# A change to a kernel

A Trainium2 kernel in raw Bass. Each change is traced through the code before it is run; then its result is given, and at the end why.

## The kernel

This version passes the check below. Parts that the changes do not touch are left out, as marked.

~~~python
import concourse.bass as bass
from concourse import mybir
from contextlib import ExitStack
def flamingo_gated_layer(
    nc: bass.Bass,
    x: bass.AP,
    ctx_img: bass.AP,
    g_xattn: bass.AP,
    g_ffn: bass.AP,
    Wq: bass.AP,
    bq: bass.AP,
    Wk: bass.AP,
# ... lines 13 to 22 left out
):
# ... lines 24 to 28 left out
    P = 128
    B, S, D = x.shape
    LKV, DI = ctx_img.shape[1], ctx_img.shape[2]
    H = 16
    DK = D // H
    SCALE = float(DK) ** -0.5
    E, NCH, _, WCOLS = w_moe.shape
# ... lines 36 to 40 left out
    KD = D // P
    KI = DI // P
    HG = H // KD
    TB = 2 * P
    NB = T // TB
    NBB = NB // B
# ... lines 47 to 49 left out
    ROW = D + 8
# ... lines 51 to 54 left out
    with ExitStack() as whole:
        def sem(name):
            return whole.enter_context(nc.semaphore(name))
        stepped = {name: sem(f"stepped_{name}") for name in ("pool", "dve", "sp")}
# ... lines 59 to 61 left out
        ident = whole.enter_context(nc.sbuf_tensor("ident", [P, P], fp32))
        counts = whole.enter_context(nc.sbuf_tensor("counts", [1, E], i32))
        staged = whole.enter_context(nc.sbuf_tensor("staged", [P, 2 * H * LKV], fp32))
        early_hi, early_lo = (whole.enter_context(nc.sbuf_tensor(f"early_{h}", [P, KD, HG * LKV], f32r)) for h in ("hi", "lo"))
        later_hi, later_lo = (whole.enter_context(nc.sbuf_tensor(f"later_{h}", [P, H, P], f32r)) for h in ("hi", "lo"))
        bank = [whole.enter_context(nc.psum_tensor(f"bank{i}", [P, 512], fp32)) for i in range(8)]
# ... lines 68 to 72 left out
        raw_loaded = [sem(f"raw_loaded{i}") for i in range(2)]
        w_hi, w_lo = sem("w_hi"), sem("w_lo")
# ... lines 75 to 85 left out
        with ExitStack() as stage:
            def sb(name, shape, dt=fp32):
                return stage.enter_context(nc.sbuf_tensor(name, shape, dt))
# ... lines 89 to 94 left out
            gates = sb("gates", [P, 2])
            bqT = sb("bqT", [P, KD])
            bkT = sb("bkT", [P, KD])
            bv_row = sb("bv_row", [1, D])
            gamma_b = sb("gamma_b", [P, D])
            beta_b = sb("beta_b", [P, D])
            gbo_b = sb("gbo_b", [P, D])
            rwT = sb("rwT", [P, KD, E])
            wq_hi, wq_lo = (sb(f"wq_{h}", [P, KD, D], f32r) for h in ("hi", "lo"))
            wo_hi, wo_lo = (sb(f"wo_{h}", [P, KD, D], f32r) for h in ("hi", "lo"))
            k_hi, k_lo = ([t] + [sb(f"k_{h}{b}", [P, KD, HG * LKV], f32r) for b in range(1, B)]
# ... lines 106 to 110 left out
            probs = staged[:, :].rearrange("p (a h t) -> p a h t", a=2, h=H)
            pT = sb("pT", [P, H, TB])
            aT_hi, aT_lo = (sb(f"aT_{h}", [P, KD, TB], f32r) for h in ("hi", "lo"))
            xres = sb("xres", [P, 2, D])
            row = sb("row", [P, 2, ROW])
# ... lines 116 to 132 left out
            onehot = sb("onehot", [P, 2, TOPK, E])
            chosen = sb("chosen", [P, 2, E])
            before = sb("before", [P, 2, E])
            prod = sb("prod", [P, 2, TOPK, E])
            pos = sb("pos", [P, 2, TOPK])
# ... lines 138 to 149 stand in the diff
            shift1_mean, shift1_ready = sem("shift1_mean"), sem("shift1_ready")
            x_ready, x_hi, x_lo = sem("x_ready"), sem("x_hi"), sem("x_lo")
            q_ready, q_hi, q_lo = sem("q_ready"), sem("q_hi"), sem("q_lo")
            s_ready, max_ready, exp_done = sem("s_ready"), sem("max_ready"), sem("exp_done")
            rs_ready, pn_ready = sem("rs_ready"), sem("pn_ready")
            pt_ready, pt_first, pt_second = sem("pt_ready"), sem("pt_first"), sem("pt_second")
            v_ready, a_hi, a_lo = sem("v_ready"), sem("a_hi"), sem("a_lo")
            xb_ready, o_ready, x1_ready = sem("xb_ready"), sem("o_ready"), sem("x1_ready")
            stats2_ready, var2_ready, rstd2_ready, row_ready = (
                sem(n) for n in ("stats2_ready", "var2_ready", "rstd2_ready", "row_ready"))
            n_ready, xnT_ready = sem("n_ready"), sem("xnT_ready")
            l_ready, logits_ready, gap_ready, e1_ready = (
                sem(n) for n in ("l_ready", "logits_ready", "gap_ready", "e1_ready"))
            chosen_ready, c_ready, c_read, slot_ready, scattered = (
                sem(n) for n in ("chosen_ready", "c_ready", "c_read", "slot_ready", "scattered"))
            sums_ready, counts_ready = sem("sums_ready"), sem("counts_ready")
# ... lines 166 to 174 stand in the diff
            V_BANK = [bank[4], bank[4]]
            O_BANK = bank[6:8]
            N_BANK = [bank[6], bank[5]]
            L_BANK = C_BANK = bank[5]
            LAST = NB - 1
            is_last = lambda blk: isinstance(blk, int) and blk == LAST
            v_bank = lambda blk, i: (bank[4], bank[1])[i] if is_last(blk) else V_BANK[i]
            o_bank = lambda blk, a: bank[2 + a] if is_last(blk) else O_BANK[a]
            n_bank = lambda blk, a: bank[a] if is_last(blk) else N_BANK[a]
            l_bank = lambda blk: bank[4] if is_last(blk) else L_BANK
            res_of = lambda blk: xin if is_last(blk) else xres
# ... lines 186 to 191 stand in the diff
                with eng.Fori(3, NBB) as n:
                    step(n, 0, 0)
                step(NBB, 1, 0)
                with eng.Fori(NBB + 1, NB - 2) as n:
# ... lines 196 to 198 left out
            def has(n, ahead):
                return not isinstance(n, int) or 0 <= n + ahead < NB
            with nc.Block(no_gpsimd_drain=True) as block:
                @block.sync
                def _(sp):
                    def load_xin(blk):
                        sp.dma_start(xin[:, :, :], x_tok[bass.ds(blk * TB, TB), :].rearrange("(a p) d -> p a d", p=P))\
                          .then_inc(xin_loaded, 16)
                    def load_xres(blk):
# ... lines 208 to 237 stand in the diff
                    def fill(part, parts=(0, 10, 22, 34, FILLS)):
                        for i in range(parts[part], parts[part + 1]):
                            sp.dma_start(flat[:, i * 2 * ROW:(i + 1) * 2 * ROW], zeros[:, :]).then_inc(zero_filled, 16)
                    fill(0)
                    def step(n, b_s, b_v):
                        if has(n, 2):
                            sp.wait_ge(x_ready, 2 * (n + 1) + 2)
                            load_xin(n + 2)
                        if isinstance(n, int) and n < 3:
                            fill(n + 1)
                        if is_last(n):
                            sp.wait_ge(x_ready, 2 * NB)
                            load_xin(LAST)
                        if has(n, -2) and has(n, -1):
                            wait_apart(sp, "sp", x1_stored, 16 * (n - 1))
                            sp.wait_ge(row_ready, 2 * (n - 2) + 2)
                            load_xres(n - 1)
                        if has(n, -1):
                            sp.wait_ge(x1_ready, 2 * (n - 1) + 2)
                            sp.dma_start(out_tok[bass.ds((n - 1) * TB, TB), :].rearrange("(a p) d -> p a d", p=P),
                                         xres[:, :, :]).then_inc(x1_stored, 16)
                    steps(sp, step)
                    sp.wait_ge(pt_ready, 2 * KD * NB)
                    sp.dma_start(raw[0], w_moe[0:1, 0, :, :].rearrange("e p w -> (e p) w")).then_inc(raw_loaded[0], 16)
                    sp.wait_ge(x1_ready, 2 * NB)
                    sp.dma_start(out_tok[LAST * TB:NB * TB, :].rearrange("(a p) d -> p a d", p=P), xin[:, :, :])\
                      .then_inc(x1_stored, 16)
                    sp.wait_ge(x1_stored, 16 * NB)
                @block.gpsimd
                def _(pool):
                    nc.gpsimd.memset(zeros[:, :], 0.0).then_inc(consts_ready, 1)
# ... lines 269 to 272 left out
                    nc.gpsimd.memset(before[:, 0, :], 0.0).then_inc(cleared, 1)
                    pool.wait_ge(cleared, 1)
# ... lines 275 to 280 left out
                    nc.gpsimd.iota(tok_count[:, :], pattern=[[-P, 2]], base=T, channel_multiplier=-1,
                                   allow_small_or_imprecise_dtypes=True).then_inc(consts_ready, 1)
                    def rstd_x(blk):
                        wait_apart(pool, "pool", stats1_ready, blk + 1)
                        nc.gpsimd.tensor_scalar_add(var1[:, :], mv1[:, :, 1], EPS).then_inc(var1_ready, 1)
                        pool.wait_ge(var1_ready, blk + 1)
                        nc.gpsimd.tensor_tensor(rstd1[:, :], var1[:, :], neg_half[:, :], ALU.pow)\
                          .then_inc(rstd1_ready, 1)
                        pool.wait_ge(rstd1_ready, blk + 1)
# ... lines 290 to 299 stand in the diff
                        nc.gpsimd.tensor_tensor(probs[:, :, heads, :], probs[:, :, heads, :],
                                                rsums[:, :, heads].unsqueeze(3).to_broadcast([P, 2, HG, LKV]),
                                                ALU.mult).then_inc(pn_ready, 1)
                    def rstd_x1(blk):
                        wait_apart(pool, "pool", stats2_ready, blk + 1)
                        nc.gpsimd.tensor_scalar(var2[:, :], mv2[:, :, 1], 1.0 + EPS, EPS * EPS,
                                                ALU.mult, ALU.add).then_inc(var2_ready, 1)
                        pool.wait_ge(var2_ready, blk + 1)
                        nc.gpsimd.tensor_tensor(rstd2[:, :], var2[:, :], neg_half[:, :], ALU.pow)\
# ... lines 309 to 315 stand in the diff
                            pool.wait_ge(xres_loaded, 16 * blk + 16)
                        res = res_of(blk)
                        nc.gpsimd.tensor_tensor(res[:, :, :], res[:, :, :],
                                                gbo_b[:, :].unsqueeze(1).to_broadcast([P, 2, D]),
                                                ALU.add).then_inc(xb_ready, 1)
                    def scatter(blk):
                        wait_apart(pool, "pool", slot_ready, blk + 1)
                        if isinstance(blk, int) and blk == 0:
                            pool.wait_ge(zero_filled, 16 * (E * CAP // P // 2))
                        for a in range(2):
                            for k in range(TOPK):
                                nc.gpsimd.indirect_dma_start(
# ... lines 328 to 330 left out
                                    bounds_check=E * CAP - 1, oob_is_err=False).then_inc(scattered, 16)
                    pool.wait_ge(xn_ready, 2)
                    rstd_x(1)
                    def step(n, b_s, b_v):
# ... lines 335 to 341 left out
                            rstd_x(n + 2)
                        if has(n, 0):
                            norm(n, 1)
                        if has(n, -1):
# ... lines 346 to 351 stand in the diff
                    norm(LAST, KD - 1)
                    rstd_x1(LAST - 1)
                    scatter(LAST - 2)
                    add_bias(LAST)
                    for a in range(2):
                        wait_apart(pool, "pool", stats2_ready, LAST + a + 1)
                        nc.gpsimd.tensor_scalar(var2[:, a:a + 1], mv2[:, a, 1:2], 1.0 + EPS, EPS * EPS,
                                                ALU.mult, ALU.add).then_inc(var2_ready, 1)
                        pool.wait_ge(var2_ready, LAST + a + 1)
                        nc.gpsimd.tensor_tensor(rstd2[:, a:a + 1], var2[:, a:a + 1], neg_half[:, a:a + 1], ALU.pow)                          .then_inc(rstd2_ready, 1)
                    scatter(LAST - 1)
                    scatter(LAST)
# ... lines 364 to 372 stand in the diff
                            nc.scalar.copy(xT_hi[:, 2 * i:2 * i + 2, :],
                                           X_BANK[i][:, :].rearrange("p (k t) -> p k t", k=2)).then_inc(x_hi, 1)
                    def q_halves(blk, i):
                        act.wait_ge(q_ready, 2 * blk + i + 1)
                        for m in (2 * i, 2 * i + 1):
                            nc.scalar.activation(qT_hi[:, m, :], Q_BANK[i][:, (m % 2) * TB:(m % 2 + 1) * TB],
                                                 ACT.Identity, bias=bqT[:, m:m + 1]).then_inc(q_hi, 1)
                    def exps(blk, idx):
# ... lines 381 to 384 left out
                        for hh in range(HG):
                            h = HG * g + hh
                            ins = nc.scalar.activation(probs[:, t, h, :], S_BANK[t][:, hh * LKV:(hh + 1) * LKV], ACT.Exp,
                                                       bias=neg_max[:, t, h:h + 1], accum_out=sums[:, t, h:h + 1])
                        ins.then_inc(exp_done, 1)
                    def pT_first(blk, g):
                        act.wait_ge(pt_ready, 2 * KD * blk + 2 * g + 1)
                        nc.scalar.copy(pT[:, HG * g:HG * (g + 1), 0:P],
                                       PT_BANK[0][:, :].rearrange("p (h t) -> p h t", h=HG)).then_inc(pt_first, 1)
# ... lines 394 to 397 left out
                    def norm_x(blk):
                        act.wait_ge(shift1_ready, blk + 1)
                        for a in range(2):
                            nc.scalar.activation(xin[:, a, :], xin[:, a, :], ACT.Identity, bias=shift1[:, a:a + 1],
                                                 scale=rstd1[:, a:a + 1]).then_inc(xn_ready, 1)
                    def rows_T(blk):
                        for a in range(2):
                            act.wait_ge(n_ready, 2 * blk + a + 1)
                            nc.scalar.copy(xnT[:, a, :, :], n_bank(blk, a)[:, :].rearrange("p (k t) -> p k t", k=KD))\
                              .then_inc(xnT_ready, 1)
                    def second_exp(blk):
                        act.wait_ge(gap_ready, blk + 1)
# ... lines 410 to 435 stand in the diff
                            if has(n, -1):
                                pT_first(n - 1, 1)
                            if has(n, 0):
# ... lines 439 to 448 stand in the diff
                            exps(n, 2)
                            exps(n, 3)
                        if has(n, -1):
# ... lines 452 to 475 left out
                    for i in range(NU):
                        nc.scalar.copy(unit(w12_hi, w3_hi, 0, i), raw_unit(0, i)).then_inc(w_hi, 1)
# ... lines 478 to 480 left out
                def _(dve):
# ... lines 482 to 491 left out
                    def stats_x(blk):
                        dve.wait_ge(xin_loaded, 16 * blk + 16)
                        for a in range(2):
                            nc.vector.bn_stats(bn1[:, a, :], xin[:, a, :]).then_inc(stats1_done, 1)
                        wait_apart(dve, "dve", stats1_done, 2 * blk + 2)
                        for a in range(2):
                            ins = nc.vector.bn_aggr(mv1[:, a, :], bn1[:, a, :])
                        ins.then_inc(stats1_ready, 1)
                    def x_rest(blk):
                        for i in range(2):
                            dve.wait_ge(x_hi, 2 * blk + i + 1)
                            nc.vector.tensor_tensor(xT_lo[:, 2 * i:2 * i + 2, :],
                                                    X_BANK[i][:, :].rearrange("p (k t) -> p k t", k=2),
                                                    xT_hi[:, 2 * i:2 * i + 2, :].bitcast(fp32), ALU.subtract)\
                              .then_inc(x_lo, 1)
                    def q_rest(blk, i):
                        dve.wait_ge(q_hi, KD * blk + 2 * i + 2)
                        for m in (2 * i, 2 * i + 1):
                            nc.vector.scalar_tensor_tensor(
# ... lines 511 to 555 stand in the diff
                        nc.vector.tensor_reduce(neg_max[:, t, HG * g:HG * (g + 1)],
                                                S_BANK[t][:, :].rearrange("p (h t) -> p h t", h=HG),
                                                AX.X, ALU.max, negate=True).then_inc(max_ready, 1)
                    def recips(blk, g):
                        heads = slice(HG * g, HG * (g + 1))
                        dve.wait_ge(exp_done, 2 * KD * blk + 2 * g + 2)
                        nc.vector.reciprocal(rsums[:, :, heads], sums[:, :, heads]).then_inc(rs_ready, 1)
                    def pT_second(blk, g):
                        dve.wait_ge(pt_ready, 2 * KD * blk + 2 * g + 2)
                        nc.vector.tensor_copy(pT[:, HG * g:HG * (g + 1), P:TB],
                                              PT_BANK[1][:, :].rearrange("p (h t) -> p h t", h=HG)).then_inc(pt_second, 1)
                    def a_rest(blk, i):
                        dve.wait_ge(a_hi, 2 * blk + i + 1)
                        nc.vector.tensor_tensor(aT_lo[:, 2 * i:2 * i + 2, :],
                                                v_bank(blk, i)[:, :].rearrange("p (k t) -> p k t", k=2),
                                                aT_hi[:, 2 * i:2 * i + 2, :].bitcast(fp32), ALU.subtract).then_inc(a_lo, 1)
                    def x1(blk, a):
# ... lines 573 to 575 left out
                        nc.vector.scalar_tensor_tensor(out=res[:, a, :], in0=o_bank(blk, a)[:, :],
                                                       scalar=gates[:, 0:1], in1=res[:, a, :],
                                                       op0=ALU.mult, op1=ALU.add).then_inc(x1_ready, 1)
                    def stats_x1(blk):
                        dve.wait_ge(x1_ready, 2 * blk + 2)
                        for a in range(2):
                            done(nc.vector.bn_stats(bn2[:, a, :], xres[:, a, :]))
                        settle(blk)
                        for a in range(2):
                            ins = nc.vector.bn_aggr(mv2[:, a, :], bn2[:, a, :])
# ... lines 586 to 591 stand in the diff
                        for a in range(2):
                            done(nc.vector.scalar_tensor_tensor(out=row[:, a, 0:D], in0=xres[:, a, :],
                                                                scalar=mv2[:, a, 0:1], in1=gamma_b[:, :],
                                                                op0=ALU.subtract, op1=ALU.mult))
                        settle(blk)
                        for a in range(2):
                            nc.vector.scalar_tensor_tensor(out=row[:, a, 0:D], in0=row[:, a, 0:D],
                                                           scalar=rstd2[:, a:a + 1], in1=beta_b[:, :],
                                                           op0=ALU.mult, op1=ALU.add).then_inc(row_ready, 1)
# ... lines 601 to 608 left out
                    def tail_rows(blk, tiles):
# ... lines 610 to 613 left out
                        else:
                            dve.wait_ge(zero_filled, 16 * (E * CAP // P // 2))
# ... lines 616 to 622 left out
                        for a in tiles:
                            nc.vector.scalar_tensor_tensor(out=to[:, a, 0:D], in0=to[:, a, 0:D],
                                                           scalar=rstd2[:, a:a + 1], in1=beta_b[:, :],
                                                           op0=ALU.mult, op1=ALU.add).then_inc(row_ready, 1)
# ... lines 627 to 650 left out
                    def place(blk):
                        dve.wait_ge(chosen_ready, blk + 1)
                        dve.wait_ge(c_ready, blk + 1)
                        nc.vector.tensor_tensor(
                            prod[:, :, :, :], onehot[:, :, :, :],
                            l_bank(blk)[:, 0:2 * E].rearrange("p (a e) -> p a e", a=2).unsqueeze(2).to_broadcast([P, 2, TOPK, E]),
                            ALU.mult).then_inc(c_read, 1)
# ... lines 658 to 755 left out
                    for i in range(NU):
                        dve.wait_ge(w_hi, i + 1)
                        nc.vector.tensor_tensor(unit(w12_lo, w3_lo, 0, i), raw_unit(0, i),
                                                unit(w12_hi, w3_hi, 0, i).bitcast(fp32), ALU.subtract).then_inc(w_lo, 1)
                @block.tensor
                def _(pe):
                    def passes(out_ap, pairs):
                        n, at = 3 * len(pairs), 0
                        for (s_hi, s_lo), (m_hi, m_lo) in pairs:
                            for st, mv in ((s_hi, m_hi), (s_hi, m_lo), (s_lo, m_hi)):
# ... lines 766 to 773 stand in the diff
                    for k in range(KD):
# ... lines 775 to 789 stand in the diff
                            for kk in range(2):
                                for a in range(2):
                                    last = nc.tensor.transpose(X_BANK[i][:, kk * TB + a * P:kk * TB + (a + 1) * P],
                                                               xin[:, a, (2 * i + kk) * P:(2 * i + kk + 1) * P], ident[:, :])
                            last.then_inc(x_ready, 1)
                    def queries(blk, i):
                        pe.wait_ge(x_lo, 2 * blk + 2)
                        for m in (2 * i, 2 * i + 1):
                            last = passes(Q_BANK[i][:, (m % 2) * TB:(m % 2 + 1) * TB],
                                          [((wq_hi[:, k, m * P:(m + 1) * P], wq_lo[:, k, m * P:(m + 1) * P]),
                                            (xT_hi[:, k, :], xT_lo[:, k, :])) for k in range(KD)])
                        last.then_inc(q_ready, 1)
                    def scores(n, idx, b):
# ... lines 803 to 806 left out
                        passes(S_BANK[t][:, :], [((qT_hi[:, g, t * P:(t + 1) * P], qT_lo[:, g, t * P:(t + 1) * P]),
                                                  (k_hi[b][:, g, :], k_lo[b][:, g, :]))]).then_inc(s_ready, 1)
                    def probs_T(blk, g):
                        pe.wait_ge(pn_ready, KD * blk + g + 1)
# ... lines 811 to 827 left out
                    def attention_out(blk, a):
                        pe.wait_ge(a_lo, 2 * blk + 2)
                        passes(o_bank(blk, a)[:, :],
                               [((aT_hi[:, k, a * P:(a + 1) * P], aT_lo[:, k, a * P:(a + 1) * P]),
                                 (wo_hi[:, k, :], wo_lo[:, k, :])) for k in range(KD)]).then_inc(o_ready, 1)
# ... lines 833 to 839 left out
                    def router(blk):
                        pe.wait_ge(xnT_ready, 2 * blk + 2)
                        for a in range(2):
                            for k in range(KD):
                                last = nc.tensor.matmul(l_bank(blk)[:, a * E:(a + 1) * E], xnT[:, a, k, :], rwT[:, k, :],
                                                        start=(k == 0), stop=(k == KD - 1))
                        last.then_inc(l_ready, 1)
                    def positions(blk):
                        pe.wait_ge(chosen_ready, blk + 1)
                        both = l_bank(blk)[:, 0:2 * E]
                        nc.tensor.matmul(both, upper[:, :], chosen[:, :, :].rearrange("p a e -> p (a e)"),
# ... lines 851 to 866 stand in the diff
                            if has(n, -3):
                                pe.wait_ge(c_read, n - 2)
                            queries(n, 1)
# ... lines 870 to 892 left out
                        if has(n, -1):
                            pe.wait_ge(a_lo, 2 * (n - 1) + 1)
                            heads(n - 1, 1, b_v)
# ... lines 896 to 908 stand in the diff
                        if has(n, -2):
                            positions(n - 2)
                        if has(n, -1):
# ... lines 912 to 934 left out
                    nc.tensor.matmul(bank[0][:, 0:E], ones[:, :], chosen[:, 0, :], start=True, stop=True).then_inc(counts_ready, 1)
        with ExitStack() as stage:
            def sb(name, shape, dt=fp32):
                return stage.enter_context(nc.sbuf_tensor(name, shape, dt))
# ... lines 939 to 964 left out
            xrow_loaded = [sem(f"xrow_loaded{i}") for i in range(NXL)]
            xa_tp, xa_hi, xa_lo = sem("xa_tp"), sem("xa_hi"), sem("xa_lo")
            xb_tp, xb_hi, xb_lo = sem("xb_tp"), sem("xb_hi"), sem("xb_lo")
            g_ready, u_ready = sem("g_ready"), sem("u_ready")
            silu_ready, h32_ready = sem("silu_ready"), sem("h32_ready")
            hhi_ready, hlo_ready = sem("hhi_ready"), sem("hlo_ready")
            y_ready, y_added, y_cleared = sem("y_ready"), sem("y_added"), sem("y_cleared")
            yout_ready, yout_free = sem("yout_ready"), sem("yout_free")
            weights_ready, added, idx_done = sem("weights_ready"), sem("added"), sem("idx_done")
# ... lines 974 to 1068 left out
            with nc.Block(no_gpsimd_drain=True) as block:
                @block.sync
                def _(sp):
# ... lines 1072 to 1077 left out
                    with sp.Fori(0, E - 1) as e:
                        for c in range(NCH):
                            sp.wait_ge(w_lo, units_before(e, c + 1))
                            load_weights(e + (c + 2) // NCH, (c + 2) % NCH, c % 2)
                            if c == 1:
                                wait_apart(sp, "sp", weights_ready, e + 1)
                                sp.wait_ge(xb_lo, XB * e + XB)
                                for s in range(NXL):
                                    load_slots(sp, e + 1, s)
                    for c in range(NCH - 1):
                        sp.wait_ge(w_lo, units_before(E - 1, c + 1))
                        load_weights(E - 1 if c + 2 < NCH else 0, (c + 2) % NCH, c % 2)
                        if c == 1:
                            wait_apart(sp, "sp", weights_ready, E)
                            sp.wait_ge(xb_lo, XB * E)
# ... lines 1093 to 1095 left out
                def _(pool):
# ... lines 1097 to 1099 left out
                    with pool.Fori(0, E) as e:
# ... lines 1101 to 1109 left out
                        nc.gpsimd.tensor_tensor(wdiff[:, :], wdiff[:, :], first_is_e[:, :], ALU.mult).then_inc(idx_done, 1)
                        pool.wait_ge(idx_done, 3 * e + 3)
                        nc.gpsimd.tensor_tensor(wslot[:, :], wdiff[:, :], xrow[:, :, C_W1], ALU.add).then_inc(weights_ready, 1)
                        nc.gpsimd.tensor_scalar_add(e_now[:, :], e_now[:, :], 1.0).then_inc(idx_done, 1)
                        wait_apart(pool, "pool", idx_done, 3 * e + 4)
                        def scatters(nt):
                            for t in reversed(range(NT)):
# ... lines 1117 to 1119 left out
                                nc.gpsimd.indirect_dma_start(
                                    out=out_tok, out_offset=bass.IndirectOffsetOnAxis(ap=token[:, i:i + 1], axis=0),
                                    in_=yout[:, i, :] if t < nt else nothing[:, :], in_offset=None,
                                    bounds_check=T - 1, oob_is_err=False, compute_op=ALU.add).then_inc(added, 16)
# ... lines 1124 to 1127 left out
                def _(act):
                    def w_high(par, i):
                        nc.scalar.copy(unit(w12_hi, w3_hi, par, i), raw_unit(par, i)).then_inc(w_hi, 1)
# ... lines 1131 to 1137 left out
                    def chunk(nt, e, c, par, half, first, last):
# ... lines 1139 to 1147 left out
                        def scaled(t):
                            act.wait_ge(y_added, downs_done(nt, tiles, t))
                            nc.scalar.activation(yout[:, t, :], yacc[:, t, :], ACT.Copy,
                                                 scale=wslot[:, t:t + 1]).then_inc(yout_ready, tile_of(nt, t))
# ... lines 1152 to 1189 left out
                def _(dve):
                    def w_low(par, i, at):
                        dve.wait_ge(w_hi, at + i + 1)
                        nc.vector.tensor_tensor(unit(w12_lo, w3_lo, par, i), raw_unit(par, i),
                                                unit(w12_hi, w3_hi, par, i).bitcast(fp32), ALU.subtract).then_inc(w_lo, 1)
                    def x_low(i, high, at, done):
                        dve.wait_ge(high, at)
                        cols = slice(i * P, (i + 1) * P)
                        nc.vector.tensor_tensor(xT_lo[:, :, cols], XBK[i % 2][:, :].rearrange("p (k t) -> p k t", k=KD),
                                                xT_hi[:, :, cols].bitcast(fp32), ALU.subtract).then_inc(done, 1)
# ... lines 1200 to 1202 left out
                    def chunk(nt, e, c, par, half, first, last):
# ... lines 1204 to 1208 left out
                        def add(t, at, opens, y=None):
# ... lines 1210 to 1269 left out
                def _(pe):
# ... lines 1271 to 1288 left out
                    def chunk(nt, e, c, par, half, first, last):
# ... lines 1290 to 1298 left out
                        def g1(b):
                            W = BLOCKS[nt][b] * P
                            cols = slice(first_tile(nt, b) * P, first_tile(nt, b + 1) * P)
# ... lines 1302 to 1329 left out
                        def g2(t, b, earlier, y=None):
# ... lines 1331 to 1339 left out
                            cols = slice((t - first_tile(nt, b)) * P, (t - first_tile(nt, b) + 1) * P)
# ... lines 1341 to 1409 left out
~~~

## The check

Each version is built for the chip and then run in the instruction-level simulator with its race detector on. The run must end, and the outputs must be finite and agree with the reference within bounds. A version can fail by a data race, a semaphore race, a deadlock, NaN or inf, wrong values, a read of memory that it has not written, or a refusal by the build. The simulator fills memory that was never written with NaN and refuses most reads of bytes that still belong to an earlier tile.

## Change 1, to the kernel above

~~~diff
--- before.py
+++ after.py
@@ -138,12 +138,17 @@
             over = sb("over", [P, 2, TOPK])
             slotf = sb("slotf", [P, 2, TOPK])
             slot, last_slot = (sb(f"{n}slot", [P, 2, TOPK], i32) for n in ("", "last_"))
-            kv_loaded, wq_loaded, wo_loaded, late_loaded = (
-                sem(n) for n in ("kv_loaded", "wq_loaded", "wo_loaded", "late_loaded"))
-            consts_ready, prep_pe, prep_act, prep_dve, prep_pool = (
-                sem(n) for n in ("consts_ready", "prep_pe", "prep_act", "prep_dve", "prep_pool"))
+            ctx_loaded, wk_loaded, wq_loaded, wv_loaded, gates_loaded, wo_loaded, late_loaded = (
+                sem(n) for n in ("ctx_loaded", "wk_loaded", "wq_loaded", "wv_loaded", "gates_loaded", "wo_loaded", "late_loaded"))
+            turned, k_made, v_made = sem("turned"), sem("k_made"), sem("v_made")
+            k_biased, k_rounded = sem("k_biased"), sem("k_rounded")
+            wq_rounded, wo_rounded, gates_ready = sem("wq_rounded"), sem("wo_rounded"), sem("gates_ready")
+            turned_read, wq_split, k0_split, vals_ready, late_ready = (
+                sem(n) for n in ("turned_read", "wq_split", "k0_split", "vals_ready", "late_ready"))
+            k1_rounded, k1_split = sem("k1_rounded"), sem("k1_split")
+            consts_ready, k0_cleared = sem("consts_ready"), sem("k0_cleared")
             zero_filled = sem("zero_filled")
-            cleared, prep_split = sem("cleared"), sem("prep_split")
+            cleared = sem("cleared")
             xin_loaded, xres_loaded, x1_stored = sem("xin_loaded"), sem("xres_loaded"), sem("x1_stored")
             stats1_done, stats1_ready, var1_ready, rstd1_ready, xn_ready = (
                 sem(n) for n in ("stats1_done", "stats1_ready", "var1_ready", "rstd1_ready", "xn_ready"))
@@ -166,9 +171,12 @@
             rows_done, tail_done = sem("rows_done"), sem("tail_done")
             whole_rows = lambda ap, k: ap.rearrange("p (k a) n -> p k (a n)", k=k)
             DH = D // LKV
-            N_KV = 10
-            wq_raw, wo_raw = (whole_rows(probs[:, i, :, :], KD) for i in range(2))
-            wk_raw, wv_raw = (whole_rows(probs[:, 1, i * KI * DH:(i + 1) * KI * DH, :], KI) for i in range(2))
+            wq_raw = whole_rows(probs[:, 0, :, :], KD)
+            early = pT[:, :, :].rearrange("p h t -> p (h t)")
+            wk_raw, wv_raw = (early[:, i * KI * D:(i + 1) * KI * D].rearrange("p (k n) -> p k n", k=KI) for i in range(2))
+            wo_raw = early[:, 2 * KI * D:2 * KI * D + KD * D].rearrange("p (k n) -> p k n", k=KD)
+            assert 2 * KI * D + KD * D == H * TB
+            bias_rows = xres
             S_BANK, PT_BANK = bank[0:2], bank[2:4]
             X_BANK = bank[6:8]
             Q_BANK = [bank[7], bank[5]]
@@ -186,6 +194,8 @@
             slot_of = lambda blk: last_slot if is_last(blk) else slot
             spare_row = zeros[:, :].rearrange("p (a r) -> p a r", a=2)
             row_of = lambda blk: spare_row if isinstance(blk, int) and blk == LAST - 1 else row
+            keys = lambda b, rows: row[rows, b, 0:KD * LKV].rearrange("p (m t) -> p m t", m=KD)
+            diagonal = [(slice(DK * hh, DK * (hh + 1)), slice(LKV * hh, LKV * (hh + 1))) for hh in range(HG)]
             def steps(eng, step):
                 for n in range(3):
                     step(n, 0, 0)
@@ -208,30 +218,26 @@
                         sp.dma_start(xres[:, :, :], x_tok[bass.ds(blk * TB, TB), :].rearrange("(a p) d -> p a d", p=P))\
                           .then_inc(xres_loaded, 16)
                     wide = lambda w: w.rearrange("(k p) n -> p k n", p=P)
-                    kv_parts = [
-                        (row[:, :, 0:DI], ctx_img.rearrange("b s d -> s b d")),
-                        (row[0:E, 0, DI:DI + D // 2], router_w[:, 0:D // 2]),
-                        (row[0:E, 1, DI:DI + D // 2], router_w[:, D // 2:D]),
-                        (wk_raw, wide(Wk)),
-                        (bkT[:, :], bk.rearrange("(m p) -> p m", p=P)),
-                        (bqT[:, :], bq.rearrange("(m p) -> p m", p=P)),
-                        (bv_row[:, :], bv.rearrange("(a n) -> a n", a=1)),
-                        (gates[:, 0:1], g_xattn.partition_broadcast(P)),
-                        (gates[:, 1:2], g_ffn.partition_broadcast(P)),
-                        (wv_raw, wide(Wv)),
-                    ]
-                    assert len(kv_parts) == N_KV
-                    for dst, src in kv_parts:
-                        sp.dma_start(dst, src, allow_slow_non_contiguous=True).then_inc(kv_loaded, 16)
                     load_xin(0)
+                    for dst, src in ((row[:, :, 0:DI], ctx_img.rearrange("b s d -> s b d")),
+                                     (row[0:E, 0, DI:DI + D // 2], router_w[:, 0:D // 2]),
+                                     (row[0:E, 1, DI:DI + D // 2], router_w[:, D // 2:D]),
+                                     (bias_rows[0:KD, 0, 0:P], bk.rearrange("(m p) -> m p", p=P)),
+                                     (bias_rows[0:KD, 1, 0:P], bq.rearrange("(m p) -> m p", p=P))):
+                        sp.dma_start(dst, src).then_inc(ctx_loaded, 16)
+                    sp.dma_start(wk_raw, wide(Wk)).then_inc(wk_loaded, 16)
                     sp.dma_start(wq_raw, wide(Wq)).then_inc(wq_loaded, 16)
-                    load_xres(0)
+                    sp.dma_start(wv_raw, wide(Wv)).then_inc(wv_loaded, 16)
+                    sp.dma_start(bv_row[:, :], bv.rearrange("(a n) -> a n", a=1)).then_inc(wv_loaded, 16)
+                    sp.dma_start(wo_raw, wide(Wo)).then_inc(wo_loaded, 16)
+                    for i, g in enumerate((g_xattn, g_ffn)):
+                        sp.dma_start(gates[:, i:i + 1], g.partition_broadcast(P), allow_slow_non_contiguous=True)\
+                          .then_inc(gates_loaded, 16)
+                    sp.wait_ge(x_ready, 2)
+                    load_xin(1)
                     for dst, src in ((gbo_b, bo), (gamma_b, ln_gamma), (beta_b, ln_beta)):
                         sp.dma_start(dst[:, :], src.partition_broadcast(P)).then_inc(late_loaded, 16)
-                    sp.wait_ge(x_ready, 2)
-                    load_xin(1)
-                    sp.wait_ge(prep_pe, 3)
-                    sp.dma_start(wo_raw, wide(Wo)).then_inc(wo_loaded, 16)
+                    load_xres(0)
                     sp.wait_ge(consts_ready, 1)
                     flat = xbuf.rearrange("(p r) n -> p (r n)", p=P)
                     FILLS = E * CAP // P // 2
@@ -290,10 +296,22 @@
                         nc.gpsimd.tensor_tensor(shift1[:, :], mv1[:, :, 0], rstd1[:, :], ALU.mult).then_inc(shift1_mean, 1)
                         wait_apart(pool, "pool", shift1_mean, blk + 1)
                         nc.gpsimd.tensor_scalar(shift1[:, :], shift1[:, :], -1.0, None, ALU.mult).then_inc(shift1_ready, 1)
-                    for t in k_hi + k_lo:
+                    for t in (k_hi[0], k_lo[0]):
                         last = nc.gpsimd.memset(t[:, :, :].bitcast(fp32), 0.0)
-                    last.then_inc(prep_pool, 1)
+                    last.then_inc(k0_cleared, 1)
                     rstd_x(0)
+                    for t in k_hi[1:] + k_lo[1:]:
+                        last = nc.gpsimd.memset(t[:, :, :].bitcast(fp32), 0.0)
+                    last.then_inc(cleared, 1)
+                    def later_keys():
+                        pool.wait_ge(cleared, 2)
+                        pool.wait_ge(k_biased, B * KD)
+                        for rows, cols in diagonal:
+                            nc.gpsimd.tensor_copy(k_hi[1][rows, :, cols], keys(1, rows)).then_inc(k1_rounded, 1)
+                        pool.wait_ge(k1_rounded, HG)
+                        for rows, cols in diagonal:
+                            nc.gpsimd.tensor_tensor(k_lo[1][rows, :, cols], keys(1, rows),
+                                                    k_hi[1][rows, :, cols].bitcast(fp32), ALU.subtract).then_inc(k1_split, 1)
                     def norm(blk, g):
                         heads = slice(HG * g, HG * (g + 1))
                         pool.wait_ge(rs_ready, KD * blk + g + 1)
@@ -309,7 +327,7 @@
                           .then_inc(rstd2_ready, 1)
                     def add_bias(blk):
                         if isinstance(blk, int) and blk == 0:
-                            pool.wait_ge(prep_dve, 5)
+                            pool.wait_ge(late_ready, 1)
                         if is_last(blk):
                             pool.wait_ge(xin_loaded, 16 * NB + 16)
                         else:
@@ -346,6 +364,8 @@
                             add_bias(n - 1)
                         if has(n, 0):
                             norm(n, 2)
+                        if isinstance(n, int) and n == 0:
+                            later_keys()
                         if has(n, -2) and not is_last(n):
                             scatter(n - 2)
                     steps(pool, step)
@@ -364,9 +384,6 @@
                     pool.wait_ge(scattered, 64 * NB)
                 @block.scalar
                 def _(act):
-                    act.wait_ge(kv_loaded, 16 * N_KV)
-                    nc.scalar.activation(gates[:, :], gates[:, :], ACT.Tanh).then_inc(prep_act, 1)
-                    nc.scalar.mul(bkT[:, :], bkT[:, :], SCALE).then_inc(prep_act, 1)
                     def x_halves(blk):
                         for i in range(2):
                             act.wait_ge(x_ready, 2 * blk + i + 1)
@@ -410,26 +427,25 @@
                         nc.scalar.activation(e1[:, :, :], gap[:, :, :], ACT.Exp).then_inc(e1_ready, 1)
                     norm_x(0)
                     act.wait_ge(wq_loaded, 16)
-                    nc.scalar.copy(wq_hi[:, :, :], wq_raw).then_inc(prep_act, 1)
+                    for k in range(KD):
+                        nc.scalar.copy(wq_hi[:, k, :], wq_raw[:, k, :]).then_inc(wq_rounded, 1)
                     x_halves(0)
-                    act.wait_ge(prep_act, 2)
-                    act.wait_ge(prep_pe, 2)
-                    for b in range(B):
-                        for m in range(KD):
-                            nc.scalar.activation(row[:, b, m * LKV:(m + 1) * LKV], bank[4 + b][:, m * LKV:(m + 1) * LKV],
-                                                 ACT.Identity, bias=bkT[:, m:m + 1], scale=SCALE).then_inc(prep_act, 1)
+                    act.wait_ge(k0_cleared, 1)
+                    act.wait_ge(k_biased, KD)
+                    for rows, cols in diagonal:
+                        nc.scalar.copy(k_hi[0][rows, :, cols], keys(0, rows)).then_inc(k_rounded, 1)
+                    act.wait_ge(wo_loaded, 16)
+                    nc.scalar.copy(wo_hi[:, :, :], wo_raw).then_inc(wo_rounded, 1)
+                    act.wait_ge(gates_loaded, 32)
+                    nc.scalar.activation(gates[:, :], gates[:, :], ACT.Tanh).then_inc(gates_ready, 1)
                     q_halves(0, 0)
-                    act.wait_ge(prep_dve, 2)
+                    act.wait_ge(wq_split, 1)
                     def step(n, b_s, b_v):
                         if has(n, -1):
                             exps(n - 1, 6)
                             exps(n - 1, 7)
                         if isinstance(n, int) and n == 0:
                             exps(n, 0)
-                            norm_x(1)
-                            act.wait_ge(wo_loaded, 16)
-                            nc.scalar.copy(wo_hi[:, :, :], wo_raw).then_inc(prep_act, 1)
-                            act.wait_ge(prep_dve, 5)
                         else:
                             if has(n, 1):
                                 norm_x(n + 1)
@@ -439,10 +455,14 @@
                                 exps(n, 0)
                         if has(n, 0):
                             exps(n, 1)
+                            if isinstance(n, int) and n == 0:
+                                norm_x(1)
                             q_halves(n, 1)
                         if has(n, 1):
                             x_halves(n + 1)
                         if has(n, -1):
+                            if isinstance(n, int) and n == 1:
+                                act.wait_ge(late_ready, 1)
                             pT_first(n - 1, 2)
                             a_halves(n - 1, 0)
                         if has(n, 0):
@@ -511,45 +531,48 @@
                                 out=qT_lo[:, m, :], in0=Q_BANK[i][:, (m % 2) * TB:(m % 2 + 1) * TB],
                                 scalar=bqT[:, m:m + 1], in1=qT_hi[:, m, :].bitcast(fp32),
                                 op0=ALU.add, op1=ALU.subtract).then_inc(q_lo, 1)
-                    dve.wait_ge(prep_pe, 1)
+                    stats_x(0)
                     dve.wait_ge(consts_ready, 2)
+                    dve.wait_ge(turned, 1)
                     ctxT = xnT
                     for b in range(B):
                         nc.vector.tensor_copy(ctxT[:, b, 0:KI, :], bank[b][:, 0:KI * P].rearrange("p (k t) -> p k t", k=KI))
-                    nc.vector.tensor_copy(rwT[:, :, :], bank[2][:, 0:KD * E].rearrange("p (k e) -> p k e", k=KD))\
-                      .then_inc(prep_dve, 1)
-                    stats_x(0)
-                    dve.wait_ge(prep_act, 3)
-                    nc.vector.tensor_tensor(wq_lo[:, :, :], wq_raw, wq_hi[:, :, :].bitcast(fp32), ALU.subtract)\
-                      .then_inc(prep_dve, 1)
+                    nc.vector.tensor_copy(rwT[:, :, :], bank[2][:, 0:KD * E].rearrange("p (k e) -> p k e", k=KD))
+                    nc.vector.tensor_scalar(bkT[:, :], bank[2][:, KD * E:KD * E + KD], SCALE, None, ALU.mult)
+                    nc.vector.tensor_copy(bqT[:, :], bank[2][:, KD * E + KD:KD * E + 2 * KD]).then_inc(turned_read, 1)
+                    def keys_biased(b):
+                        dve.wait_ge(turned_read, 1)
+                        dve.wait_ge(k_made, b + 1)
+                        for m in range(KD):
+                            nc.vector.tensor_scalar(row[:, b, m * LKV:(m + 1) * LKV], bank[4 + b][:, m * LKV:(m + 1) * LKV],
+                                                    SCALE, bkT[:, m:m + 1], ALU.mult, ALU.add).then_inc(k_biased, 1)
+                    keys_biased(0)
+                    for k in range(KD):
+                        dve.wait_ge(wq_rounded, k + 1)
+                        last = nc.vector.tensor_tensor(wq_lo[:, k, :], wq_raw[:, k, :], wq_hi[:, k, :].bitcast(fp32),
+                                                       ALU.subtract)
+                    last.then_inc(wq_split, 1)
                     x_rest(0)
-                    dve.wait_ge(prep_pool, 1)
-                    dve.wait_ge(prep_act, 3 + B * KD)
-                    keys = lambda b, rows: row[rows, b, 0:KD * LKV].rearrange("p (m t) -> p m t", m=KD)
-                    diagonal = [(slice(DK * hh, DK * (hh + 1)), slice(LKV * hh, LKV * (hh + 1))) for hh in range(HG)]
-                    for b in range(B):
-                        for rows, cols in diagonal:
-                            last = nc.vector.tensor_copy(k_hi[b][rows, :, cols], keys(b, rows))
-                    last.then_inc(prep_split, 1)
-                    dve.wait_ge(prep_split, 1)
-                    for b in range(B):
-                        for rows, cols in diagonal:
-                            last = nc.vector.tensor_tensor(k_lo[b][rows, :, cols], keys(b, rows),
-                                                           k_hi[b][rows, :, cols].bitcast(fp32), ALU.subtract)
-                    last.then_inc(prep_dve, 1)
+                    keys_biased(1)
+                    for i, (rows, cols) in enumerate(diagonal):
+                        dve.wait_ge(k_rounded, i + 1)
+                        last = nc.vector.tensor_tensor(k_lo[0][rows, :, cols], keys(0, rows),
+                                                       k_hi[0][rows, :, cols].bitcast(fp32), ALU.subtract)
+                    last.then_inc(k0_split, 1)
                     q_rest(0, 0)
                     def late_splits():
                         stats_x(1)
-                        dve.wait_ge(prep_pe, 3)
+                        dve.wait_ge(v_made, 1)
                         for b in range(B):
                             last = nc.vector.tensor_copy(vals[b][:, :, :], bank[2 + b][:, :].rearrange("p (h d) -> p h d", h=H))
-                        last.then_inc(prep_dve, 1)
-                        dve.wait_ge(prep_act, 4 + B * KD)
+                        last.then_inc(vals_ready, 1)
+                        dve.wait_ge(wo_rounded, 1)
                         nc.vector.tensor_tensor(wo_lo[:, :, :], wo_raw, wo_hi[:, :, :].bitcast(fp32), ALU.subtract)
+                        dve.wait_ge(gates_ready, 1)
                         dve.wait_ge(late_loaded, 48)
                         for a in range(2):
                             nc.vector.memset(row[:, a, D:ROW], 0.0)
-                        nc.vector.tensor_scalar(gbo_b[:, :], gbo_b[:, :], gates[:, 0:1], None, ALU.mult).then_inc(prep_dve, 1)
+                        nc.vector.tensor_scalar(gbo_b[:, :], gbo_b[:, :], gates[:, 0:1], None, ALU.mult).then_inc(late_ready, 1)
                     def maxima(n, idx):
                         g, t = divmod(idx, 2)
                         dve.wait_ge(s_ready, 2 * KD * n + idx + 1)
@@ -586,6 +609,8 @@
                         ins.then_inc(stats2_ready, 1)
                     def rows(blk):
                         dve.wait_ge(rstd2_ready, blk + 1)
+                        if isinstance(blk, int) and blk == 0:
+                            dve.wait_ge(k1_split, HG)
                         if not isinstance(blk, int) or blk > 0:
                             dve.wait_ge(scattered, 64 * blk)
                         dve.wait_ge(stats2_ready, blk + 1)
@@ -766,8 +791,8 @@
                                 last = nc.tensor.matmul(out_ap, st, mv, start=(at == 0), stop=(at == n - 1))
                                 at += 1
                         return last
-                    pe.wait_ge(kv_loaded, 16 * N_KV)
                     pe.wait_ge(consts_ready, 2)
+                    pe.wait_ge(ctx_loaded, 16 * 5)
                     for b in range(B):
                         for k in range(KI):
                             nc.tensor.transpose(bank[b][:, k * P:(k + 1) * P], row[:, b, k * P:(k + 1) * P], ident[:, :])
@@ -775,15 +800,17 @@
                         a, c = divmod(k, KD // 2)
                         last = nc.tensor.transpose(bank[2][:, k * E:(k + 1) * E],
                                                    row[0:E, a, DI + c * P:DI + (c + 1) * P], ident[0:E, 0:E])
-                    last.then_inc(prep_pe, 1)
-                    pe.wait_ge(prep_dve, 1)
+                    for i in range(2):
+                        last = nc.tensor.transpose(bank[2][:, KD * E + i * KD:KD * E + (i + 1) * KD],
+                                                   bias_rows[0:KD, i, 0:P], ident[0:KD, 0:KD])
+                    last.then_inc(turned, 1)
                     ctxT = xnT
-                    for b in range(B):
+                    def keys_made(b):
                         for m in range(KD):
                             for k in range(KI):
                                 last = nc.tensor.matmul(bank[4 + b][:, m * LKV:(m + 1) * LKV], wk_raw[:, k, m * P:(m + 1) * P],
                                                         ctxT[:, b, k, :], start=(k == 0), stop=(k == KI - 1))
-                    last.then_inc(prep_pe, 1)
+                        last.then_inc(k_made, 1)
                     def transposes_x(blk):
                         pe.wait_ge(xn_ready, 2 * blk + 2)
                         for i in range(2):
@@ -851,16 +878,23 @@
                                          start=True, stop=False)
                         nc.tensor.matmul(both, ones[:, :], before[:, :, :].rearrange("p a e -> p (a e)"),
                                          start=False, stop=True).then_inc(c_ready, 1)
+                    pe.wait_ge(turned_read, 1)
+                    pe.wait_ge(wk_loaded, 16)
+                    keys_made(0)
                     transposes_x(0)
+                    keys_made(1)
+                    pe.wait_ge(wq_split, 1)
+                    queries(0, 0)
+                    pe.wait_ge(wv_loaded, 32)
                     for b in range(B):
                         for k in range(KI):
                             nc.tensor.matmul(bank[2 + b][:, :], ctxT[:, b, k, :], wv_raw[:, k, :], start=(k == 0), stop=False)
                         last = nc.tensor.matmul(bank[2 + b][:, :], ones[0:1, :], bv_row[:, :], start=False, stop=True)
-                    last.then_inc(prep_pe, 1)
-                    pe.wait_ge(prep_dve, 2)
-                    queries(0, 0)
-                    pe.wait_ge(prep_dve, 3)
+                    last.then_inc(v_made, 1)
+                    pe.wait_ge(k0_split, 1)
                     def step(n, b_s, b_v):
+                        if isinstance(n, int) and n == NBB:
+                            pe.wait_ge(k1_split, HG)
                         if has(n, 0):
                             scores(n, 0, b_s)
                             scores(n, 1, b_s)
@@ -896,13 +930,13 @@
                         if has(n, -2):
                             router(n - 2)
                         if isinstance(n, int) and n == 0:
-                            pe.wait_ge(prep_dve, 4)
+                            pe.wait_ge(vals_ready, 1)
                         if has(n, 0):
                             probs_T(n, 0)
                             scores(n, 6, b_s)
                         if has(n, -1):
                             if isinstance(n, int) and n == 1:
-                                pe.wait_ge(prep_dve, 5)
+                                pe.wait_ge(late_ready, 1)
                             attention_out(n - 1, 0)
                         if has(n, 0):
                             scores(n, 7, b_s)
~~~

### Trace

1. Hunks in order.
- Semaphores: `kv_loaded` and `prep_*` give way to one semaphore per event.
- Views: `wk_raw`, `wv_raw`, `wo_raw` move from `probs` to `pT`; `bias_rows = xres`.
- `keys` and `diagonal` move to the outer scope.
- SP: loads reordered; `bk`, `bq` land in `xres[0:KD, 0/1, 0:P]`; `load_xres(0)` moves last; the `prep_pe` wait goes.
- Pool: key memsets split into `k0_cleared` and `cleared`; new `later_keys`, called in step 0; `add_bias` waits on `late_ready`.
- ACT: `wq_hi` per k, `k_hi[0]`, `wo_hi` and Tanh in the prologue; `norm_x(1)` moves; `late_ready` wait in step 1.
- DVE: `bkT`, `bqT` read from `bank[2]`; `keys_biased`; `rows(0)` waits on `k1_split`.
- PE: bias transposes into `bank[2]`; `keys_made(b)`; values after `queries(0, 0)`.

2. Shapes. `S_BANK[t]` holds HG·LKV = 512 columns and `KD * LKV` fits one bank. With a 128-row context, LKV = 128, HG = 4, KD = 4, D = 512, DK = 32. The assertion reads 2·KI·512 + 2048 = 16·256 = 4096, which needs KI = 2. The old code placed `wk_raw` and `wv_raw` in `probs[:, 1]`: 2·KI·DH = 16 heads with DH = 4 gives KI = 2. The assertion holds.

3. Are the `bias_rows` reads finished before `load_xres(0)` overwrites `xres`? PE waits `ctx_loaded` 80, transposes the rows and increments `turned`. PE then waits `turned_read` 1, which DVE raises after `dve.wait_ge(turned, 1)`, before `transposes_x(0)` raises `x_ready` to 2. SP has `sp.wait_ge(x_ready, 2)` ahead of `load_xres(0)`. That chain orders both the PE reads and the bias DMA writes ahead of the new load.

4. DMA semaphores. `ctx_loaded` is waited at 80 of 80, `wv_loaded` at 32 of 32, `gates_loaded` at 32 of 32, `late_loaded` at 48 of 48. `xin_loaded` 16 is met only by block 0, because `load_xin(1)` follows `x_ready` 2. No partial count is used.

5. `cleared` gains a second increment. The first, from the `before` memset, is followed by `pool.wait_ge(cleared, 1)` on the same engine, ahead of the key memsets. `later_keys` waits for 2, the total. Both waits are unambiguous.

6. Keys. `keys_biased(0)` writes `row[:, 0, 0:512]` over the context and router bytes. PE finished reading those at `turned`, which DVE waited on. `bkT` is covered by `dve.wait_ge(turned_read, 1)`. ACT waits `k_biased` 4, raised by DVE alone, and `k0_cleared` 1. DVE writes `k_lo[0]` after `k_rounded`, which carries the clear. Pool waits `k_biased` 8, then `k1_rounded` 4. `rows(0)` overwrites `row` only after `k1_split` 4. GpSimd touches SBUF only, at partition starts 0, 32, 64, 96. The bias value `SCALE·psum + SCALE·bk` equals the old one.

7. Banks 4 and 5. `keys_made(1)` writes `bank[5]`, and `keys_biased(1)` reads it. `Q_BANK[1]` is also `bank[5]`, written by `queries(0, 1)` in PE step 0. PE waits `k0_split` 1 before the steps, and DVE raises it on a compute instruction issued after `keys_biased(1)`. The Trainium skill, PSUM — Partial Sum Buffer, gives VectorE a strict FIFO queue, so that wait closes it. `queries(0, 0)` writes `bank[7]` after `x_lo` 2.

8. Banks 2 and 3. The value matmuls overwrite `bank[2]` after `turned_read`. `probs_T(0, 0)` reuses both banks after `pe.wait_ge(vals_ready, 1)`.

9. Is `bqT` ready for `q_halves(0, 0)`? It waits `q_ready` 1, raised by PE after `turned_read`. DVE's `q_rest` waits `q_hi`, downstream of the same chain.

10. `probs[:, 0]` holds `wq_raw`. ACT waits `wq_split` 1 before the first `exps`. `probs[:, 1]` no longer holds weights, so the removed waits on it are not missed.

11. `pT` now holds raw weights. Head h covers columns 256h to 256h+255. Heads 0–3 are `wk_raw` (0–1023), heads 4–7 are `wv_raw` (1024–2047), heads 8–15 are `wo_raw`.
- `pT_first(0, 0)` and `pT_second(0, 0)` wait on `pt_ready` from `probs_T(0, 0)`, which follows `vals_ready`, hence `v_made`, hence all PE reads of `wk_raw` and `wv_raw`.
- Group 1 follows the same chain.
- Group 2 overwrites `wo_raw`. ACT places `act.wait_ge(late_ready, 1)` before `pT_first(0, 2)`. `late_ready` rides on the DVE instruction issued after the `wo_lo` subtraction.
- `pT_second(0, 2)` runs on DVE, the same engine as that subtraction. It waits `pt_ready` 6. Where `late_splits` is called is left out; it must precede `vals_ready`, which PE needs in step 0, so it is earlier in DVE order. ACT's read of `wo_raw` is covered by `dve.wait_ge(wo_rounded, 1)`.
- The remaining pair is a DVE read followed by a later DVE write, with several semaphored DVE instructions and cross-engine waits between them.

12. `gates`. Tanh follows `gates_loaded` 32, and DVE waits `gates_ready` 1 before its first use. `wo_hi` and `wo_lo` reach PE through `late_ready` in step 1.

13. Does moving `norm_x(1)` deadlock? It waits `shift1_ready` 2. Pool's `rstd_x(1)` needs `xn_ready` 2 and `stats1_ready` 2, the latter from `stats_x(1)` at the head of `late_splits`. `exps(0, 1)` now precedes it and needs the second maximum from DVE. If `late_splits` comes first, its waits on other engines and on DMAs are `xin_loaded` 32, `v_made`, `wo_rounded`, `gates_ready` and `late_loaded`; all are raised in prologues or by DMA. If it comes later, the maximum needs only `s_ready` 2. PE issues `scores(0, 0)` and `scores(0, 1)` first in the step, before any `transposes_x(1)`. No cycle appears.

14. Prologue order. DVE `stats_x(0)` needs only `xin`. Pool `rstd_x(0)` feeds ACT `norm_x(0)`, which feeds `transposes_x(0)`. DVE then waits `k_made` 1, `wq_rounded` 1 to 4, `x_hi`, `k_made` 2, `k_rounded`. PE issues `keys_made(1)` right after the transposes. ACT's `k_biased` 4 was raised earlier. `q_halves(0, 0)` follows the `wo` and gate loads, which SP issues before its first wait. `consts_ready` 2 is raised ahead of the Pool memsets. Every wait has an earlier producer.

15. Legality. The fp32 transposes take 4 partitions in and write 4 columns at `KD * E`; they fit while 4E + 8 ≤ 512, and E ≤ 128 partitions leaves only E above 126 in doubt. The value of E is left out. Pool writes `f32r` outputs with `tensor_copy` and `tensor_tensor`; the Trainium skill does not say whether GpSimd may do so, and the existing memsets go through a bitcast. Each new DVE instruction has at most one PSUM input. The two SBUF inputs of each subtraction start on the same partition.

16. Weighing. No certain fault shows in the printed lines. The riskiest new accesses are the `pT` overwrite of `wo_raw`, closed for ACT by `act.wait_ge(late_ready, 1)` and for `pT_second` by its wait for `pt_ready` 6, and `load_xres(0)` over `bias_rows`, closed by `sp.wait_ge(x_ready, 2)`. The GpSimd `f32r` writes stay an open build and rounding question. The version is expected to pass.

Verdict before the run: it passes the check (chance of passing: 66 in 100).

### Result

The version failed with a data race.

~~~text
RaceCondition: Serialization hazard (Pool instruction with Q7 core 2 reading SBUF partitions 32-47 then Pool instruction with Q7 core 0 reading SBUF partitions 32-47): the earlier instruction is Pool instruction #34 and engine Pool is only synchronized with Pool instructions through #31 when the current instruction issues; two Q7 cores both reading, or both writing, the same 16 SBUF partitions at the same time can corrupt data and hang the Pool engine (seen on trn2 hardware). Make the Pool engine wait for the earlier instruction's completion before it issues the current one.
Earlier instruction:
I-308 :  PL TensorTensor wait:S[rs_ready]>=3 out=[dt.float32@staged_set+1024:[[4096, 128], [2048, 2], [1, 512]]] in=[dt.float32@staged_set+1024:[[4096, 128], [2048, 2], [1, 512]], dt.float32@rsums_set+8:[[32, 128], [16, 2], [1, 4], [0, 128]]] op=AluOpType.mult  update:S[pn_ready]++1
Current instruction:
I-312 :  PL TensorCopy out=[dt.float32r@k_hi1_set+65664:[[2048, 32], [512, 4], [1, 128]]] in=[dt.float32@row_set+33800:[[1040, 32], [1, 512]]]  update:S[k1_rounded]++1
~~~

## Trying a fix

The earlier instruction, `norm(0, 2)`, covers 128 partitions from 0, so core 2 reads 32-47. The current one is the first `later_keys` copy on `rows` 32-63. Cores count from the operand's start, so core 0 reads 32-47. Neither `cleared` nor `k_biased` waits for the third `pn_ready`, and Pool is synchronized only through #31, not #34. The change's call of `later_keys()` right after `norm(n, 2)` brings them together; step 6 named starts 0, 32, 64, 96 but not the cores. A repair can wait for `pn_ready` 3 before the copies. Copies among themselves use disjoint partitions, and `k1_rounded` separates them from the subtractions. The subtractions have the same slip at their end: the next 128-partition Pool instruction need not wait for them, so the repair also ends `later_keys` with a wait for `k1_split` at `HG`.

~~~diff
--- before.py
+++ after.py
@@ -307,4 +307,5 @@
                         pool.wait_ge(cleared, 2)
                         pool.wait_ge(k_biased, B * KD)
+                        pool.wait_ge(pn_ready, 3)
                         for rows, cols in diagonal:
                             nc.gpsimd.tensor_copy(k_hi[1][rows, :, cols], keys(1, rows)).then_inc(k1_rounded, 1)
@@ -313,4 +314,5 @@
                             nc.gpsimd.tensor_tensor(k_lo[1][rows, :, cols], keys(1, rows),
                                                     k_hi[1][rows, :, cols].bitcast(fp32), ALU.subtract).then_inc(k1_split, 1)
+                        pool.wait_ge(k1_split, HG)
                     def norm(blk, g):
                         heads = slice(HG * g, HG * (g + 1))
~~~

By block 0's third `norm`, `pn_ready` reaches 3, and its fourth increment is issued after the new wait. The four subtractions raise `k1_split` to `HG` before Pool goes on. Both counts come from Pool instructions already issued, so neither wait can form a cycle. Both edges of the partial-partition work are then closed. The remaining risk is a second fault hidden behind this stop, in the rearranged buffers or in left-out lines. Chance of passing: 82 in 100.

The patched version passed the check.

The run confirms that the two added waits satisfy the check, though not on a chip. The `pn_ready` wait cures the reported pair by ordering it and gives up only an overlap between Q7 cores, with the keys still on GpSimd. That the next full-width Pool instruction "need not wait" for the subtractions guesses at left-out lines; the `k1_split` wait was not tested alone. The copy in the message is the second of the four, and the only one on rows 32-63. The first, on rows 0-31, uses the same cores for the same partitions as `norm(0, 2)` does.

## Why change 1 failed

The rule comes from the message: two Q7 cores may not both read, or both write, the same 16 partitions unordered, even in different tensors. Before the change the `k_hi[1]` copies ran on VectorE, so `norm` had no such neighbour.

Harm from this very pair on a chip is not measured here. The message reports corruption and hangs on trn2. The Trainium skill, GPSIMD Engine Reference, agrees that consecutive Pool instructions are no barrier between cores.

The trace in hindsight. Step 6 left the fault out. It closed the Pool work with the true but insufficient sentence "GpSimd touches SBUF only, at partition starts 0, 32, 64, 96." The trace followed shared buffers and did not ask whether Pool instructions on different tensors need ordering. No step looked at the Pool neighbour of `later_keys()`, printed in the diff as `norm(n, 2)` directly above the call. The 32-partition slices of `diagonal`, newly used on GpSimd, marked the spot. Step 16 chose as riskiest two accesses of which neither failed. Its sentence "No certain fault shows in the printed lines" is false: both instructions of the reported pair, and the waits between them, are printed in the diff and the kernel.

Step 2 treated "2·KI·DH = 16 heads" as an equality; the old slices give only an upper bound, though the assertion held. The doubt in steps 15 and 16 about `f32r` writes on GpSimd was no fault under the check: the patched version keeps those writes, which settles nothing about the chip.

To carry over. Where operands of two GpSimd compute instructions start at different partitions, find the Q7 core that each gives to every block of 16 partitions. If different cores both read, or both write, the same block, Pool must wait for the earlier instruction's completion before it issues the later one, even where the two share no tensor.
